# A change to a kernel

A Trainium2 kernel in Tile for eight cores. Each change is traced through the code before it is run; then its result is given, and at the end why.

## The inputs

From the reference program:

~~~python
kernel_name = 'mk_sandwich_d1_jaxref_r8_02f88b'
~~~

The reference program's inputs, by name, type and shape, before any split over the cores:

~~~text
L0_attn_x: bfloat16 [8, 512, 128]
L0_attn_W_in: bfloat16 [128, 128]
L0_attn_W_router: bfloat16 [4, 128]
L0_attn_W_kv: bfloat16 [256, 128]
L0_attn_W_beta: bfloat16 [128, 128]
L0_attn_b_beta: bfloat16 [4, 32]
L0_attn_W_q: bfloat16 [32, 128]
L0_attn_W_out: bfloat16 [128, 32]
L0_ffn_w1_w: bfloat16 [512, 128]
L0_ffn_w1_s: bfloat16 [512]
L0_ffn_w2_w: bfloat16 [512, 128]
L0_ffn_w2_s: bfloat16 [512]
L0_ffn_h1_w: bfloat16 [512, 512]
L0_ffn_h1_s: bfloat16 [512]
L0_ffn_h2_w: bfloat16 [512, 512]
L0_ffn_h2_s: bfloat16 [512]
L0_ffn_w3_w: bfloat16 [128, 512]
L0_ffn_w3_s: bfloat16 [128]
~~~

## The kernel

This version passes the check below. Parts that the changes do not touch are left out, as marked.

~~~python
import math
import numpy as np
import concourse.bass as bass
from concourse import mybir
from contextlib import ExitStack
from itertools import chain
dt = mybir.dt
A = mybir.AluOpType
F = mybir.ActivationFunctionType
AX = mybir.AxisListType.X
T = 512
NB = 4
NS = 32
WS = [88, 104, 104, 112, 104]
WO = [0, 88, 192, 296, 408]
NW = len(WS)
WM = max(WS)
G = 4
PC = 24
HD = 12
TAIL_SLOT = 150
LIMIT = ((340, 520, 700), (900, 900, 1400))
EARLY = 16
f32, f16, bf16 = dt.float32, dt.float16, dt.bfloat16
def input_shard_spec():
    return {"L0_attn_x": (("core_a", "core_b", "hbm"), None, None)}
def kernel(tc, ins, outs):
    nc = tc.nc
    x_in = ins["L0_attn_x"]
    g = lambda k: ins[k][:]
    V, S, PE, GP, SP = nc.vector, nc.scalar, nc.tensor, nc.gpsimd, nc.sync
    with ExitStack() as es:
        cst = es.enter_context(tc.sbuf_pool(name="cst", bufs=1))
        big = es.enter_context(tc.sbuf_pool(name="big", bufs=1))
        dram = es.enter_context(tc.tile_pool(name="dram", bufs=1, space=bass.MemoryType.DRAM))
        sps = es.enter_context(tc.psum_pool(name="sps", bufs=1))
        mps = es.enter_context(tc.psum_pool(name="mps", bufs=2))
        hps = es.enter_context(tc.psum_pool(name="hps", bufs=1))
        rps = [sps.tile([128, 512], f32, name=f"ps{k}")[:, 0:NS] for k in range(1)]
        def bank(dtype=f32, name="bank"):
            return mps.tile([128, 2048 // (4 if dtype == f32 else 2)], dtype, name=name, bufs=3 if name == "bank" else 2)
        def pbank(dtype=f32):
            return bank(dtype, "pbank")
        ET = mybir.EngineType
        ms = es.enter_context(ExitStack())
        ms.enter_context(tc.manual_schedule(engines={ET.PE, ET.Activation, ET.DVE, ET.SP, ET.Pool}))
        xs = big.tile([128, 4, 128], bf16, name="xs")
        xsrc = x_in[0].rearrange("(c p) d -> p c d", p=128)
        SP.dma_start(out=xs[:, 0], in_=xsrc[:, 0])
        misc = np.zeros((128, 128 + 120 + 122 + 1 + 16), np.float32)
        misc[:, 0:128] = np.eye(128)
        misc[:120, 128:248] = np.arange(120)[:, None] <= np.arange(120)[None, :]
        misc[:, 248:370] = np.arange(122)[None, :]
        misc[:, 370] = np.arange(128)
        misc[:, 371:387] = (np.arange(4)[None, :] < np.arange(4)[:, None]).reshape(1, 16)
        miscd = nc.inline_tensor(np.ascontiguousarray(misc))
        miscf = cst.tile([128, 387], f32, name="miscf")
        SP.dma_start(out=miscf[:, 0:128], in_=miscd[:, 0:128])
        GP.dma_start(out=miscf[:, 128:387], in_=miscd[:, 128:387])
        ident = miscf[:, 0:128]
        iotap = miscf[:, 370:371]
        trimask = miscf[:, 371:387]
        m16 = cst.tile([128, 370], f16, name="m16")
        ident16 = m16[:, 0:128]
        tri16 = m16[:, 128:248]
        iota0 = m16[:, 248:370]
        identb = cst.tile([128, 128], bf16, name="identb")
        Mt = [big.tile([128, WM // 2, 2, 128], f16, name=f"M{h}") for h in range(2)]
        hist = big.tile([128, 128, NS], f16, name="hist")
        histT = big.tile([128, 128, NS], f16, name="histT")
        Slast = big.tile([128, NS], f16, name="Slast")
        xres = big.tile([WM, NW, 128], bf16, name="xres")
        woT = big.tile([128, 128], f32, name="woT")
        w1s = big.tile([128, 1, 512], bf16, name="w1s")
        w2s = big.tile([128, 1, 512], bf16, name="w2s")
        h1s = big.tile([128, 4, 512], bf16, name="h1s")
        h2s = big.tile([128, 4, 512], bf16, name="h2s")
        w3s = big.tile([128, 4, 128], bf16, name="w3s")
        s3b = big.tile([128, 128], bf16, name="s3b")
        wkvT = big.tile([128, NB, 64], bf16, name="wkvT")
        wbT = big.tile([128, 128], bf16, name="wbT")
        bb = big.tile([128, 128], bf16, name="bb")
        qtok = big.tile([WM, NW, NS], f32, name="qtok")
        smh = big.tile([WM, NW, NB], f32, name="smh")
        act = big.tile([WM, NW, NB], f16, name="act")
        uw16 = big.tile([WM, NW, NB], f16, name="uw16")
        xtok = big.tile([WM, NW, 128], f16, name="xtok")
        mine = big.tile([WM, NW, 128], bf16, name="mine")
        halfm = big.tile([128, 4], f32, name="halfm")
        neghalf = big.tile([128, 4], f32, name="neghalf")
        V.memset(halfm[:], 0.5)
        V.memset(neghalf[:], -0.5)
        ebase = big.tile([128, 4], f32, name="ebase")
        V.memset(ebase[:], math.e)
        histf = hist[:].rearrange("p s i -> p (s i)").bitcast(f32)
        V.memset(histf[:, 0:1536], 0.0)
        V.memset(Slast[:], 0.0)
        warm = big.tile([128, 1], f32, name="warm")
        warm2 = big.tile([128, 1], f32, name="warm2")
        S.activation(warm2[:], halfm[:, 0:1], F.Gelu)
        zf = big.tile([128, 1], f32, name="zf")
        V.memset(zf[:], 0.0)
        def clear(a, b):
            S.copy(
                Mt[1][:, a:b].rearrange("p a b c -> p (a b c)").bitcast(f32),
                zf[:].to_broadcast([128, (b - a) * 128]),
            )
        clear(0, 6)
        clear(6, 12)
        GP.tensor_tensor(warm[:], halfm[:, 0:1], halfm[:, 0:1], op=A.pow)
        GP.memset(histf[:, 1536:2048], 0.0)
        scrA = [dram.tile([NB, W, 2, NS], f16, name=f"scrA{w}") for w, W in enumerate(WS)]
        scrB = [dram.tile([NB, W, 2, NS], f16, name=f"scrB{w}") for w, W in enumerate(WS)]
        hd = [dram.tile([128, 128, NS], f16, name=f"hd{k}") for k in range(2)]
        sv = {}
        def rsqrt(pool, var, P, n, nm, eps=1e-5):
            v = pool.tile([128, n], f32, name=nm + "v")
            r = pool.tile([128, n], f32, name=nm + "r")
            V.tensor_scalar(v[0:P], var, eps, None, op0=A.add)
            sv["pow"] = GP.tensor_tensor(r[0:P], v[0:P], neghalf[0:P, 0:n], op=A.pow)
            return r
        wk = es.enter_context(tc.sbuf_pool(name="wk", bufs=2))
        wk1 = es.enter_context(tc.sbuf_pool(name="wk1", bufs=1))
        rot = {
            nm: [wk1.tile([128, NS], f16, name=f"{nm}{k}") for k in range(4)] for nm in ("U", "dZ", "th", "ct")
        }
        pst = es.enter_context(tc.sbuf_pool(name="pst", bufs=1))
        es2 = es.enter_context(ExitStack())
        stp = es2.enter_context(tc.sbuf_pool(name="stp", bufs=2))
        pes = es.enter_context(ExitStack())
        pro = pes.enter_context(tc.sbuf_pool(name="pro", bufs=1))
        wnat = pro.tile([128, 5, 128], bf16, name="wnat")
        SP.dma_start(out=wnat[:, 0], in_=g("L0_attn_W_in")[:, :])
        SP.dma_start(out=wnat[0:32, 4], in_=g("L0_attn_W_q")[:, :])
        SP.dma_start(out=wnat[32:36, 4], in_=g("L0_attn_W_router")[:, :])
        SP.dma_start(out=xs[:, 1:4], in_=xsrc[:, 1:4])
        SP.dma_start(out=wnat[:, 1:3], in_=g("L0_attn_W_kv").rearrange("(a p) d -> p a d", p=128))
        SP.dma_start(out=wnat[:, 3], in_=g("L0_attn_W_beta")[:, :])
        SP.dma_start(out=bb[:], in_=g("L0_attn_b_beta").rearrange("n i -> (n i)").partition_broadcast(128))
        wout = pro.tile([128, 32], bf16, name="wout")
        SP.dma_start(out=wout[:], in_=g("L0_attn_W_out")[:, :])
        st = pro.tile([128, 4, 6], f32, name="st")
        mv = pro.tile([128, 4, 2], f32, name="mv")
        xh = pro.tile([128, 4, 128], f32, name="xh")
        xhT = pro.tile([128, 512], f32, name="xhT")
        th0 = xh[:].rearrange("p c d -> p (c d)")
        xp = pro.tile([128, 560], f32, name="xp")
        winT = pro.tile([128, 128], f32, name="winT")
        wrq = pro.tile([128, 36], f32, name="wrq")
        lg = pro.tile([WM, NW, 4], f32, name="lg")
        mx = pro.tile([WM, NW], f32, name="mx")
        sm = pro.tile([WM, NW, 4], f32, name="sm")
        sms = pro.tile([WM, NW], f32, name="sms")
        cmp = pro.tile([WM, NW, 4, 4], f32, name="cmp")
        eq = pro.tile([WM, NW, 4, 4], f32, name="eq")
        rk = pro.tile([WM, NW, 4], f32, name="rk")
        uw = pro.tile([WM, NW, 4], f32, name="uw")
        def moments(c0, c1):
            for c in range(c0, c1):
                V.bn_stats(st[:, c], xs[:, c])
            for c in range(c0, c1):
                V.bn_aggr(mv[:, c], st[:, c])
            return rsqrt(pro, mv[:, c0:c1, 1], 128, c1 - c0, f"rx{c0}")
        def normalize(E, c0, c1, rstd):
            for c in range(c0, c1):
                E.tensor_scalar(
                    xh[:, c], xs[:, c], mv[:, c, 0:1], rstd[:, c - c0 : c - c0 + 1], op0=A.subtract, op1=A.mult
                )
# ... lines 169 to 243 left out
        def tokens(w):
            pxk = bank()
            PE.transpose(pxk[0:WM, 0:128], xp[:, WO[w] : WO[w] + WM], ident)
            S.copy(xtok[:, w], pxk[0:WM, 0:128])
        win = {}
        def prep(w):
            W = WS[w]
            WG = W + 1
# ... lines 252 to 265 left out
            posA = wk.tile([WM, 4], f32, name="posA")
            V.tensor_tensor(posA[0:W], pc[0:W], act[0:W, w], op=A.mult)
            pcv = pcb[:, 0 : 4 * W].rearrange("p (n t) -> p n t", n=4)
            cm = wk.tile([1, 1], f32, name="cm")
            ci = wk.tile([1, 1], dt.int32, name="ci", bufs=3)
            V.tensor_reduce(cm[:], pcv[0:1, :, W - 1], axis=AX, op=A.max)
            Gm = wk1.tile([WM, 4, WM + 2], f16, name="Gm")
# ... lines 273 to 275 left out
            pos = wk.tile([128, 4 * WM], f16, name="pos")
# ... lines 277 to 298 left out
            xc = wk1.tile([128, 4 * WM], f16, name="xc")
            S.copy(xc[:, 0 : 2 * W], px[:, 0 : 2 * W])
            oh = wk.tile([128, 4, WM], f16, name="oh", bufs=4)
# ... lines 302 to 304 left out
            wc = wk.tile([WM, 2, 4], f32, name="wc")
# ... lines 306 to 320 left out
            wb = wk1.tile([WM, 2, 4, 32], f16, name="wb")
# ... lines 322 to 327 left out
            ksq = wk1.tile([WM, 4, 32], f32, name="ksq")
            S.activation(ksq[0:W], kv[:, :, 0], F.Square)
            yield (202, 0, 0)
            ss = wk.tile([WM, 4], f32, name="ss")
            V.tensor_reduce(ss[0:W], ksq[0:W], axis=AX, op=A.add)
            nrm = wk.tile([WM, 4], f32, name="nrm")
            GP.tensor_tensor(nrm[0:W], ss[0:W], halfm[0:W], op=A.pow)
            yield (202, 0, 0)
            zb = wk1.tile([WM, 128], f32, name="zb")
            V.tensor_tensor(zb[0:W], pk[0:W, 256:384], bb[0:W], op=A.add)
            yield (0, 200, 0)
            tA = wk1.tile([WM, 4, 2, 32], f16, name="tA")
            tB = wk1.tile([WM, 4, 2, 32], f16, name="tB")
# ... lines 341 to 357 left out
            kn = wk.tile([WM, 4, 32], f16, name="kn")
# ... lines 359 to 371 left out
            kncol = wk.tile([128, WM], f16, name="kncol")
            wkcol = wk.tile([128, WM], f16, name="wkcol")
            okcol = wk.tile([128, WM], f16, name="okcol")
            wcol = wk.tile([128, WM], f32, name="wcol")
            omw = wk.tile([128, WM], f32, name="omw")
# ... lines 377 to 384 left out
            d["bcb"] = wk.tile([128, WM, 2, NS], f16, name="bcb")
            d["KV"] = wk.tile([128, WM, NS], f16, name="KV")
# ... lines 387 to 392 left out
        def fetchb(w, a, b):
            SP.dma_start(
                out=win[w]["bcb"][:, a:b].rearrange("p t q i -> p (t q i)"),
                in_=scrA[w][:, a:b].rearrange("n t q i -> n (t q i)").unsqueeze(1).to_broadcast([4, 32, (b - a) * 64]),
            )
        def fetch(w, a, b):
            d = win[w]
            H = WS[w] // 2
            half = int(a >= H)
            if ("stg", half) not in d:
                d["stg", half] = stp.tile([128, WM // 2, 2, NS], f16, name="stg")
            SP.dma_start(
                out=d["stg", half][:, a - half * H : b - half * H].rearrange("p t q i -> p (t q i)"),
                in_=scrB[w][:, a:b].rearrange("n t q i -> n (t q i)").unsqueeze(1).to_broadcast([4, 32, (b - a) * 64]),
            )
        def build(w, a, b, kv=True):
            d = win[w]
            L = b - a
            H = WS[w] // 2
            half = int(a >= H)
            stg = d["stg", half][:, a - half * H : b - half * H]
            mc = stp.tile([128, PC, 2, NS], f16, name="mc")
# ... lines 415 to 425 left out
        def direct(E, a, b, z):
            d = win[0]
            stg = d["stg", 0]
            for n in range(4):
                sl = slice(32 * n, 32 * n + 32)
                E.tensor_tensor(
                    Mt[0][sl, a:b, z, sl],
                    stg[sl, a:b, 1],
                    d[("okcol", "wkcol")[z]][sl, a:b].unsqueeze(2).to_broadcast([32, b - a, NS]),
                    op=A.mult,
                )
                yield
        def idle(n, then=None):
            for k in range(n):
                yield then if k + 1 == n else None
        def spread(w, a, b):
            H = WS[w] // 2
            h = 0 if a < H else 1
            mc = win[w]["mc"][a]
            for n in range(4):
                sl = slice(32 * n, 32 * n + 32)
                SP.dma_start(out=Mt[h][sl, a - h * H : b - h * H, :, sl], in_=mc[sl, 0 : b - a])
        def pieces(w, half):
            W = WS[w]
            lo, hi = (0, W // 2) if half == 0 else (W // 2, W)
            return [(a, min(a + PC, hi)) for a in range(lo, hi, PC)]
        def step(w, s, last):
            d = win[w]
            W = WS[w]
            H = W // 2
            M = Mt[0][:, s] if s < H else Mt[1][:, s - H]
# ... lines 457 to 459 left out
            U, dZ, th, ct = (rot[nm][s % 4][:] for nm in ("U", "dZ", "th", "ct"))
            first = w == 0 and s == 0
            if first:
                PE.matmul(pt, ident16, d["KV"][:, s], start=True, stop=True)
# ... lines 464 to 472 left out
            else:
# ... lines 474 to 477 left out
                PE.matmul(pt, ident16, sv["ct"], start=False, stop=True)
            if s < W - 1 and not first:
                V.tensor_tensor(dZ, prev, bcb[:, s + 1, 1], op=A.mult)
            S.activation(th, pt, F.Tanh)
# ... lines 482 to 491 left out
        def busy(n, pd, cols=128):
            for _ in range(n):
                PE.matmul(
                    pd, ident16, ident16[:, 0:cols].unsqueeze(1).to_broadcast([128, 4, cols]), start=True, stop=True
                )
        def hbank():
            return hps.tile([128, 4, NB, NS], f32, name="ph", bufs=2)[:].rearrange("p j n i -> p (j n i)")
        def flush(w, a, b):
            SP.dma_start(out=hd[w % 2][a:b].rearrange("q p i -> p q i"), in_=hist[:, a:b])
        def stats(src, P):
            st_ = wk.tile([128, 6], f32, name="lnst")
            mv_ = wk.tile([128, 2], f32, name="lnmv")
            V.bn_stats(st_[0:P], src)
            yield 144, 0, 0
            V.bn_aggr(mv_[0:P], st_[0:P])
            yield 258, 0, 0
            return mv_[0:P, 0:1], rsqrt(wk, mv_[0:P, 1:2], P, 1, "ln")[0:P]
        def layernorm(src, dst, P, wait):
            mean, r_ = yield from stats(src, P)
            yield from idle(wait, (202, 0, 0))
            V.tensor_scalar(dst, src, mean, r_, op0=A.subtract, op1=A.mult)
        def layernorm_add(src, dst, P, add, wait):
            mean, r_ = yield from stats(src, P)
            yc = wk.tile([WM, 128], f32, name="yc")
            V.tensor_scalar(yc[0:P], src, mean, None, op0=A.subtract)
            yield from idle(wait, (260, 0, 0))
            V.scalar_tensor_tensor(dst, yc[0:P], r_, add, op0=A.mult, op1=A.add)
        def hload(w, a, b):
            SP.dma_start(out=histT[a:b], in_=hd[w % 2][a:b])
        def prods(P):
            return [pst.tile([128, NS // 2, NB, NS], f16, name=f"prod{k}")[0:P] for k in range(2)]
        def readout(w, sq):
            W = WS[w]
            oh = win[w]["oh"]
            prod = prods(WM)
            hf = histT[0 : W + 1].rearrange("p (n j) i -> p n j i", n=4)
            def gather(ph, j0, half):
                for n in (0, 1) if half == 0 else (2, 3):
                    PE.matmul(
                        ph[0:W, :, n], oh[0 : W + 1, n, 0:W], hf[:, n, j0 : j0 + 4], start=True, stop=True
                    )
            def newph():
                return hps.tile([128, 4, NB, NS], f32, name="ph", bufs=2)
            def accum(q):
                PE.matmul(
                    sq[0:W],
                    ident16[0:W, 0:W],
                    prod[(q % 8) // 4][0:W, q // 8 * 4 + q % 4].rearrange("p n i -> p (n i)"),
                    start=(q == 0),
                    stop=(q == 31),
                )
            pa = newph()
            gather(pa, 0, 0)
            gather(pa, 0, 1)
            yield 258, 0, 214
            for j0 in range(0, 32, 8):
                pb = newph()
                for q in range(6):
                    if q < 2:
                        gather(pb, j0 + 4, q)
                    elif q > 3 and j0 < 24:
                        if q == 4:
                            pa = newph()
                        gather(pa, j0 + 8, q - 4)
                    for j in ((j0 - 2,), (j0,), (j0 + 1, j0 - 1), (j0 + 2, j0 + 4), (j0 + 5,), (j0 + 3,))[q]:
                        if j >= 0:
                            accum(j)
                    if q < 4:
                        j = j0 + q
                        V.tensor_scalar(
                            prod[0][0:W, j0 // 2 + q], pa[0:W, q], qtok[0:W, w, j : j + 1], None, op0=A.mult
                        )
                    if q > 1:
                        j = j0 + 2 + q
                        S.activation(
                            prod[1][0:W, j0 // 2 + q - 2], pb[0:W, q - 2], F.Copy, scale=qtok[0:W, w, j : j + 1]
                        )
                    if q == 5:
                        yield (258, 0, 321) if j0 < 24 else (0, 0, 214)
                    else:
                        yield 258 * (q < 3), 251 * (q > 0), (321, 214, 214, 321, 321)[q]
            accum(30)
            accum(31)
            yield 0, 140, 0
        def readout_last(w, sq):
            W = WS[w]
            oh = win[w]["oh"]
            prod = prods(WM)
            hi = histT[:].rearrange("p x i -> p (x i)").rearrange("p (i x) -> p i x", i=NS)
            for a in range(4):
                pt = pbank(f16) if a % 2 else hbank().bitcast(f16)
                for b in range(8):
                    PE.transpose(pt[:, b * 128 : b * 128 + 128], hist[:, :, a * 8 + b], ident16)
                    if b % 4 == 3 and a + b > 3:
                        yield
                (S.copy if a == 1 else V.tensor_copy)(hi[:, a * 8 : a * 8 + 8].rearrange("p i x -> p (i x)"), pt[:])
            hf = hi[0 : W + 1].rearrange("p i (n j) -> p n j i", n=4)
            phs = []
            def gather(q):
                ph = (pbank() if q % 2 else hbank()).rearrange("p (j n i) -> p j n i", j=4, n=NB)
                phs.append(ph)
                for n in range(4):
                    PE.matmul(
                        ph[0:W, :, n], oh[0 : W + 1, n, 0:W], hf[:, n, q * 4 : q * 4 + 4], start=True, stop=True
                    )
            for q in range(3):
                gather(q)
            for q in range(8):
                ph = phs[q]
                pr = prod[q // 4][0:W, q % 4 * 4 : q % 4 * 4 + 4]
                qs = qtok[0:W, w, q * 4 : q * 4 + 4]
                if q in (1, 4, 6):
                    for j in range(4):
                        S.activation(pr[:, j], ph[0:W, j], F.Copy, scale=qs[:, j : j + 1])
                else:
                    V.tensor_tensor(
                        pr.rearrange("p j n i -> p j (n i)"),
                        ph[0:W].rearrange("p j n i -> p j (n i)"),
                        qs.unsqueeze(2).to_broadcast([W, 4, 128]),
                        op=A.mult,
                    )
                if q + 3 < 8:
                    gather(q + 3)
                for j in range(4):
                    PE.matmul(
                        sq[0:W],
                        ident16[0:W, 0:W],
                        pr[:, j].rearrange("p n i -> p (n i)"),
                        start=(q == 0 and j == 0),
                        stop=(q == 7 and j == 3),
                    )
                yield
        def ffn(W, z):
            p1, p2 = bank(), bank()
            sl_ = wk1.tile([128, 4 * WM], f32, name="sl_")
            ha = wk.tile([128, 4 * WM], f16, name="ha")
            rr = [slice(m * W, (m + 1) * W) for m in range(4)]
            hh = [slice(0, 2 * W), slice(2 * W, 4 * W)]
            for m in range(4):
                PE.matmul(p1[:, rr[m]], w1s[:, 0, m * 128 : (m + 1) * 128], z[:, 0:W], start=True, stop=True)
            yield (0, 224, 350)
            for m in range(4):
                PE.matmul(p2[:, rr[m]], w2s[:, 0, m * 128 : (m + 1) * 128], z[:, 0:W], start=True, stop=True)
            S.activation(sl_[:, hh[0]], p1[:, hh[0]], F.Tanh, scale=0.5)
            yield (0, 224, 0)
            S.activation(sl_[:, hh[1]], p1[:, hh[1]], F.Tanh, scale=0.5)
            yield (285, 0, 0)
            for r in hh:
                V.scalar_tensor_tensor(sl_[:, r], sl_[:, r], 1.0, p1[:, r], op0=A.add, op1=A.mult)
                yield (285, 0, 0)
            for r in hh:
                V.scalar_tensor_tensor(ha[:, r], sl_[:, r], 0.5, p2[:, r], op0=A.mult, op1=A.mult)
                yield (285, 0, 0) if r is hh[0] else (0, 0, 350)
            for wt in (h1s, h2s):
                hb = wk.tile([128, 4 * WM], f16, name="hb")
                pab = (bank(), bank())
                def mm(m, kk):
                    PE.matmul(
                        pab[m // 2][:, rr[m % 2]],
                        wt[:, kk, m * 128 : (m + 1) * 128],
                        ha[:, rr[kk]],
                        start=(kk == 0),
                        stop=(kk == 3),
                    )
                for m in range(4):
                    for kk in range(4):
                        mm(m, kk)
                    if m == 2:
                        S.activation(hb[:, hh[0]], pab[0][:, hh[0]], F.Gelu)
                    yield (0, 224 * (m == 1), 350) if m < 3 else (0, 224, 0)
                S.activation(hb[:, hh[1]], pab[1][:, hh[0]], F.Gelu)
                yield (0, 0, 350)
                ha = hb
            return ha
        def ffn_last(W, z):
            sl_ = wk1.tile([128, 4 * WM], f32, name="sl_")
            ha = wk.tile([128, 4 * WM], f16, name="ha")
            rr = [slice(m * W, (m + 1) * W) for m in range(4)]
            hh = [slice(0, 2 * W), slice(2 * W, 4 * W)]
            p1 = (pbank(), pbank())
            p2 = (hbank(), hbank())
            for wt, pp in ((w1s, p1), (w2s, p2)):
                for m in range(4):
                    PE.matmul(
                        pp[m // 2][:, rr[m % 2]], wt[:, 0, m * 128 : (m + 1) * 128], z[:, 0:W], start=True, stop=True
                    )
            busy(2, bank())
            for h in range(2):
                S.activation(sl_[:, hh[h]], p1[h][:, hh[0]], F.Tanh, scale=0.5)
                V.scalar_tensor_tensor(sl_[:, hh[h]], sl_[:, hh[h]], 1.0, p1[h][:, hh[0]], op0=A.add, op1=A.mult)
                V.scalar_tensor_tensor(ha[:, hh[h]], sl_[:, hh[h]], 0.5, p2[h][:, hh[0]], op0=A.mult, op1=A.mult)
            for wt in (h1s, h2s):
                hb = wk.tile([128, 4 * WM], f16, name="hb")
                pab = (bank(), bank()) if wt is h1s else (pbank(), pbank())
                order = [(m, kk) for m in (0, 2) for kk in (0, 1)]
                for m in range(4):
                    order += [(m, kk) for kk in range(2 - m % 2 * 2, 4)]
                for m, kk in order:
                    PE.matmul(
                        pab[m // 2][:, rr[m % 2]],
                        wt[:, kk, m * 128 : (m + 1) * 128],
                        ha[:, rr[kk]],
                        start=(kk == 0),
                        stop=(kk == 3),
                    )
                for h in range(2):
                    S.activation(hb[:, hh[h]], pab[h][:, hh[0]], F.Gelu)
                ha = hb
            yield
            return ha
        def post(w):
            W = WS[w]
            wait = 3 if w + 2 < NW else 2
            sq = bank()[:, 0:128]
            yield from (readout if w + 1 < NW else readout_last)(w, sq)
            sg = wk1.tile([WM, 128], f32, name="sg")
            s2 = wk1.tile([WM, 128], f32, name="s2")
            S.activation(s2[0:W], sq[0:W], F.Square)
            s2v = s2[0:W].rearrange("p (n i) -> p n i", n=4)
            yield (202, 140, 0)
            V.tensor_tensor(s2v, s2v, smh[0:W, w].unsqueeze(2).to_broadcast([W, 4, 32]), op=A.mult)
            S.activation(sg[0:W], sq[0:W], F.Tanh, scale=0.5)
            yield (202, 0, 0)
            V.scalar_tensor_tensor(sg[0:W], sg[0:W], 1.0, s2[0:W], op0=A.add, op1=A.mult)
            yield None
            if w + 2 < NW:
                yield (0, 138, 187)
            po = bank()
            PE.transpose(po[:, 0:W], sg[0:W], ident[0:W, 0:W])
            oT = wk1.tile([128, WM], f32, name="oT")
            S.copy(oT[:, 0:W], po[:, 0:W])
            yield None
            if w + 2 < NW:
                yield (0, 0, 426)
            py = bank()
            PE.matmul(py[0:W, 0:128], oT[:, 0:W], woT[:], start=True, stop=True)
            if w + 1 == NW:
                busy(8, hbank())
            yield (198, 0, 0)
            x1 = wk.tile([WM, 128], f32, name="x1")
            yield from layernorm_add(py[0:W, 0:128], x1[0:W], W, xres[0:W, w], wait)
            yield (198, 0, 0)
            xh2 = wk.tile([WM, 128], f16, name="xh2")
            yield from layernorm(x1[0:W], xh2[0:W], W, wait)
            if w + 1 == NW:
                yield "ffn"
            else:
                yield None
            pz = bank(f16)
            PE.transpose(pz[:, 0:W], xh2[0:W], ident16[0:W, 0:W])
            z = wk.tile([128, WM], f16, name="z")
            S.copy(z[:, 0:W], pz[:, 0:W])
            yield (0, 0, 350)
            ha = yield from (ffn if w + 1 < NW else ffn_last)(W, z)
            pf = bank()
            for kk in range(4):
                PE.matmul(
                    pf[0:W, 0:128], ha[:, kk * W : (kk + 1) * W], w3s[:, kk], start=(kk == 0), stop=(kk == 3)
                )
            yield (198, 0, 0)
            yield from layernorm_add(pf[0:W, 0:128], mine[0:W, w], W, x1[0:W], wait)
        def ffn_weights():
            for nm, t_ in (("w1", w1s), ("w2", w2s), ("h1", h1s), ("h2", h2s), ("w3", w3s)):
                SP.dma_start_transpose(out=t_[:], in_=g(f"L0_ffn_{nm}_w")[:, :])
        def scales_load():
            sc = pro.tile([128, 4, 512], bf16, name="sc")
            for k, nm in enumerate(("w1", "w2", "h1", "h2")):
                SP.dma_start(out=sc[:, k], in_=g(f"L0_ffn_{nm}_s").partition_broadcast(128))
            SP.dma_start(out=s3b[:], in_=g("L0_ffn_w3_s").partition_broadcast(128))
            return sc
        def ffn_scales(w):
            for k, t_ in (((0, w1s), (1, w2s)), ((2, h1s), (3, h2s)))[w]:
                for kk in range(t_.shape[1]):
                    for q in (0, 256):
                        GP.tensor_tensor(
                            t_[:, kk, q : q + 256], t_[:, kk, q : q + 256], sc[:, k, q : q + 256], op=A.mult
                        )
            for q in range(4 if w == 0 else 0):
                GP.tensor_tensor(w3s[:, q], w3s[:, q], s3b[:], op=A.mult)
        posts = []
        def run(*gens):
            for g_ in gens:
                for _ in g_:
                    pass
        def loads(w):
            while "early" not in sv:
                yield
            for p in pieces(w, 1):
                yield from build(w, *p)
                spread(w, *p)
            while w + 1 < NW and not win.get(w + 1, {}).get("ready"):
                yield
            if w + 1 < NW:
                W1 = WS[w + 1]
                fetch(w + 1, 0, W1 // 2)
                fetchb(w + 1, 0, W1)
                if w < 2:
                    ffn_scales(w)
                if w == 0:
                    zeros(0, slice(4, 5))
                    zeros(1, slice(4, 5))
                yield from idle(5)
                for p in pieces(w + 1, 0):
                    yield from build(w + 1, *p)
                fetch(w + 1, W1 // 2, W1)
        def zeros(h, n):
            for a in list(range(0, WM // 2, 12))[n] if h == 0 else (WS[0] // 2,):
                b = min(a + 12, WM // 2)
                GP.memset(Mt[h][:, a:b].rearrange("p a b c -> p (a b c)").bitcast(f32), 0.0)
        def go(gen, n):
            for _ in range(n):
                next(gen, None)
        def pace(gen, n):
            while next(gen, posts) is not posts:
                go(gen, n - 1)
                yield
        ffn_weights()
        sc = scales_load()
        r0 = moments(0, 1)
        V.tensor_copy(identb[:], ident)
        zeros(0, slice(0, 2))
        pwt = bank(bf16)
        PE.transpose(pwt[:, 0:128], wnat[:, 0], identb[:])
        S.copy(winT[:], pwt[:, 0:128])
        normalize(V, 0, 1, r0)
        pj0, pj1, pj2 = project(0, 1), project(1, 2), project(2, 4)
        go(pj0, 1)
        pwq = pbank(bf16)
        PE.transpose(pwq[:, 0:36], wnat[0:36, 4], identb[0:36, 0:36])
        V.tensor_copy(m16[:], miscf[:, 0:370])
        V.tensor_scalar(wrq[:], pwq[:, 0:36], 0.5, None, op0=A.mult)
        go(pj0, 3)
        r1 = moments(1, 4)
        V.memset(xp[:, 512:560], 0.0)
        run(pj0)
        ro0, ro1, ro2 = route(0, 1), route(1, 2), route(2, NW)
        go(ro0, 1)
        clear(12, 18)
        clear(18, 21)
        tokens(0)
        go(ro0, 10)
        clear(21, 27)
        clear(27, 33)
        zeros(0, slice(2, 4))
        GP.memset(Mt[1][:, 33 : WS[0] // 2].rearrange("p a b c -> p (a b c)").bitcast(f32), 0.0)
        normalize(V, 1, 3, r1)
        W = WS[0]
        H0 = W // 2
        WG = W + 1
# ... lines 841 to 856 left out
        posA = wk.tile([WM, 4], f32, name="posA")
        V.tensor_tensor(posA[0:W], pc[0:W], act[0:W, 0], op=A.mult)
        pos = wk.tile([128, 4 * WM], f16, name="pos")
        S.copy(pos[:, 0 : 4 * W], pcb[:, 0 : 4 * W])
        go(pj1, 1)
        Gm = wk1.tile([WM, 4, WM + 2], f16, name="Gm")
# ... lines 863 to 873 left out
        xc = wk1.tile([128, 4 * WM], f16, name="xc")
        V.tensor_copy(xc[:, 0 : 2 * W], px[0][:, 0 : 2 * W])
        S.copy(xc[:, 2 * W : 4 * W], px[1][:, 0 : 2 * W])
        oh = wk.tile([128, 4, WM], f16, name="oh", bufs=4)
        cm = wk.tile([1, 1], f32, name="cm")
        ci = wk.tile([1, 1], dt.int32, name="ci", bufs=3)
# ... lines 880 to 907 left out
        ksq = wk1.tile([WM, 4, 32], f32, name="ksq")
        S.activation(ksq[0:W], kv[:, :, 0], F.Square)
        zb = wk1.tile([WM, 128], f32, name="zb")
        V.tensor_tensor(zb[0:W], pk[0:W, 256:384], bb[0:W], op=A.add)
        ss = wk.tile([WM, 4], f32, name="ss")
        V.tensor_reduce(ss[0:W], ksq[0:W], axis=AX, op=A.add)
        nrm = wk.tile([WM, 4], f32, name="nrm")
# ... lines 915 to 917 left out
        wc = wk.tile([WM, 2, 4], f32, name="wc")
        V.tensor_copy(wc[0:W], pw[0:W])
        tA = wk1.tile([WM, 4, 2, 32], f16, name="tA")
        tB = wk1.tile([WM, 4, 2, 32], f16, name="tB")
        S.mul(tB[0:W, :, 0], kv[:, :, 1], -1.0)
        wb = wk1.tile([WM, 2, 4, 32], f16, name="wb")
# ... lines 924 to 938 left out
        wcol = wk.tile([128, WM], f32, name="wcol")
        omw = wk.tile([128, WM], f32, name="omw")
# ... lines 941 to 945 left out
        kn = wk.tile([WM, 4, 32], f16, name="kn")
# ... lines 947 to 954 left out
        kncol = wk.tile([128, WM], f16, name="kncol")
        wkcol = wk.tile([128, WM], f16, name="wkcol")
        okcol = wk.tile([128, WM], f16, name="okcol")
        d.update(kncol=kncol, wkcol=wkcol, okcol=okcol, wcol=wcol, omw=omw, mc={})
        d["bcb"] = wk.tile([128, WM, 2, NS], f16, name="bcb")
        d["KV"] = wk.tile([128, WM, NS], f16, name="KV")
        d["stg", 0] = stp.tile([128, WM // 2, 2, NS], f16, name="stg")
        NB0, ND = 8, 12
        stg0 = d["stg", 0]
        kn32 = wk.tile([128, ND], f32, name="kn32", bufs=1)
        def rows(dst, src, a, b):
            for t in range(a, b):
                for n in range(4):
                    PE.matmul(
                        dst[32 * n : 32 * n + 32, t * 64 : t * 64 + 64],
                        ident16[0:NB0, t : t + 1].to_broadcast([NB0, 32]),
                        src[0:NB0, n].rearrange("p q i -> p (q i)"),
                        start=True,
                        stop=True,
                    )
        def evac(dst, src, a, b):
            S.copy(dst[:, a:b].rearrange("p t q i -> p (t q i)"), src[:, a * 64 : b * 64])
        pA, pB = bank(), hbank()
        ptk = pbank(f16)
        rows(pA, tA, 0, 2)
        evac(d["bcb"], pA, 0, 2)
        PE.transpose(ptk[:, 0:W], kn[0:W].rearrange("p n i -> p (n i)"), ident16[0:W, 0:W])
        rows(pB, tB, 0, 4)
        S.mul(kncol[:, 0:W], ptk[:, 0:W], -1.0)
        S.mul(kn32[:], ptk[:, 0:ND], -1.0)
        pB4 = pB.rearrange("p (t q i) -> p t q i", q=2, i=NS)
        V.tensor_tensor(
            d["KV"][:, 0:2],
            pB4[:, 0:2, 0],
            kncol[:, 0:2].unsqueeze(2).to_broadcast([128, 2, NS]),
            op=A.mult,
        )
        evac(stg0, pB, 0, 4)
        V.memset(wkcol[:, 0:1], 0.0)
        V.tensor_tensor(wkcol[:, 1:W], kncol[:, 1:W], wcol[:, 0 : W - 1], op=A.mult)
        V.tensor_tensor(okcol[:, 0:NB0], kncol[:, 0:NB0], wkcol[:, 0:NB0], op=A.subtract)
        run(direct(V, 1, 2, 1))
        run(direct(GP, 2, 4, 1))
        mid = H0 - PC
        fetchb(0, NB0, mid)
        fetch(0, NB0, mid)
        fetch(0, mid, H0)
        fetchb(0, mid, H0)
        def early():
            def kvcol(t):
                S.activation(d["KV"][:, t], stg0[:, t, 0], F.Copy, scale=kn32[:, t : t + 1])
            p1 = prep(1)
            d0 = win[0]
            zs = chain(*[direct(V, a, a + 2, 0) for a in range(2, ND, 2)])
            for s in range(ND - 2):
                if s == 6:
                    tokens(1)
                if s == 0:
                    rows(pA, tA, 2, 4)
                    evac(d["bcb"], pA, 2, 4)
                if s in (0, 2):
                    rows(pB, tB, 4 + s, 6 + s)
                    evac(stg0, pB, 4 + s, 6 + s)
                    run(direct(GP, 4 + s, 6 + s, 1))
                elif s in (1, 3):
                    rows(pA, tA, 3 + s, 5 + s)
                    evac(d["bcb"], pA, 3 + s, 5 + s)
                if s == 2:
                    V.tensor_tensor(okcol[:, NB0 : WS[0]], kncol[:, NB0 : WS[0]], wkcol[:, NB0 : WS[0]], op=A.subtract)
                if s == 4:
                    run(direct(GP, NB0, ND, 1))
                    run(build(0, ND, mid, False))
                    spread(0, ND, mid)
                    run(build(0, mid, H0))
                    fetch(0, H0, WS[0])
                    spread(0, mid, H0)
                    fetchb(0, H0, WS[0])
                    sv["early"] = True
                    for w in range(NW):
                        SP.dma_start(out=xres[0 : WS[w], w], in_=x_in[0, WO[w] : WO[w] + WS[w]])
                kvcol(s + 2)
                go(zs, 2 if s else 4)
                go(ro1, 2 if s > 4 else 1)
                if s > 6:
                    next(p1)
                if s == ND - 3:
                    for a in range(ND, mid, 4):
                        V.tensor_tensor(
                            d0["KV"][:, a : a + 4],
                            stg0[:, a : a + 4, 0],
                            kncol[:, a : a + 4].unsqueeze(2).to_broadcast([128, 4, NS]),
                            op=A.mult,
                        )
                yield
            run(zs)
            for _ in p1:
                go(ro1, 1)
                yield
            run(ro1)
            for n in range(4):
                V.tensor_scalar(oh[:, n, 0 : WS[0]], pos[:, n * WS[0] : (n + 1) * WS[0]], iotap, None, op0=A.is_equal)
                yield
        def rest():
            yield from pj2
            for w in range(2, NW):
                tokens(w)
                yield
            for _ in range(6):
                next(ro2)
                yield
            wo4 = pro.tile([128, 4, 32], bf16, name="wo4")
            V.tensor_copy(wo4[:], wout[:].unsqueeze(1).to_broadcast([128, 4, 32]))
            yield
            pwo = bank(bf16)
            PE.transpose(pwo[:, 0:128], wo4[:].rearrange("p a b -> p (a b)"), identb[:])
            V.tensor_copy(woT[:], pwo[:, 0:128])
            yield
            GP.memset(mine[:].rearrange("p w d -> p (w d)"), 0.0)
            yield from pace(ro2, 2)
        posts.append(rest())
        sv.update(S1=Slast[:])
        cost = {}
        ahead = {}
        def window0(s, pr):
            slots = 2 - int(next(pr, 0) is None)
            for g_ in list(posts[:slots] if s >= 7 else ()):
                if next(g_, posts) is posts:
                    posts.remove(g_)
        def side(w, s, pr):
            used = [0, 0, 0]
            def offer(g_, key=None):
                need = cost.get(g_) or (0, 0, 0)
                if any(used) and any(u + n > l for u, n, l in zip(used, need, LIMIT[w + 1 == NW])):
                    return True
                r = next(g_, posts)
                cost[g_] = r if isinstance(r, tuple) else None
                for k in range(3):
                    used[k] += need[k]
                return r is not posts
            offer(pr)
            todo = (posts if s >= HD else posts[:-1])[:2]
            for g_ in todo if w + 1 < NW else todo + todo * (s % 4 == 0 and len(todo) == 1):
                if g_ in posts and not offer(g_):
                    posts.remove(g_)
            if w + 2 < NW and s >= WS[w] // 2 - EARLY:
                g_, k = ahead.get(w + 2) or (prep(w + 2), 0)
                if k < 24:
                    offer(g_)
                    k += 1
                ahead[w + 2] = g_, k
        for w in range(NW):
            W = WS[w]
            H = W // 2
            UN = H + (12 if w + 1 == NW else 0)
            ld = loads(w)
            pr = early() if w == 0 else ahead[w + 1][0] if w + 1 in ahead else prep(w + 1) if w + 1 < NW else iter(())
            for s in range(UN):
                if s == H - 1:
                    run(pr, ld)
                    if w == 0:
                        run(*posts)
                        posts.clear()
                step(w, s, s == UN - 1)
                if s % 8 == 7 and w + 1 < NW:
                    flush(w, s - 7, s + 1)
                next(ld, None)
                if w:
                    side(w, s, pr)
                else:
                    window0(s, pr)
                if s == H - 6:
                    cnt = nc.values_load(win[w]["ci"][0:1, 0:1], min_val=0, max_val=W)
            if w + 1 < NW:
                flush(w, H - H % 8, H + 1)
                hload(w, 0, H + 1)
                for p in pieces(w + 1, 0):
                    spread(w + 1, *p)
            PE.addr_align(256, offset=(TAIL_SLOT - (43 if w + 1 < NW else 43 + G) * ((W - UN) // G)) % 256, max_nops=0)
            pd = pbank()[:, 0:480] if w + 1 == NW else None
            with ExitStack() as nest:
                for s0 in range(UN, W, G):
                    nest.enter_context(tc.If(cnt > s0))
                    for s in range(s0, s0 + G):
                        step(w, s, s == s0 + G - 1)
                        if w + 1 == NW:
                            busy(1, pd, 120)
            sv.update(S1=Slast[:], S2=None)
            if w + 1 < NW:
                flush(w, H + 1, W + 1)
                hload(w, H + 1, W + 1)
                posts.append(post(w))
        pes.close()
        es2.close()
        evp = es.enter_context(tc.sbuf_pool(name="evp", bufs=1))
        def send(cc, every, w0, w1):
            (recv,) = cc.sems
            cc.remote_dma_broadcast_einops(
                every[:].rearrange("p r w d -> p r (w d)"),
                mine[:, w0:w1].rearrange("p w d -> p (w d)"),
                remote_sem=recv,
                repeat="R p f -> S p R f",
            )
            cc.wait_inc(recv, 16, acquire=[every[:]])
        def store(every, w0, w1):
            for w in range(w0, w1):
                SP.dma_start(
                    out=outs[0][:, WO[w] : WO[w] + WS[w]].rearrange("b p d -> p b d"),
                    in_=every[0 : WS[w], :, w - w0],
                )
        L = NW - 1
        every0 = evp.tile([WM, 8, L, 128], bf16, name="every0")
        every1 = evp.tile([WM, 8, 1, 128], bf16, name="every1")
        groups = [list(range(8))]
        tail = post(L)
        next(tail)
        with tc.collective(replica_groups=groups, shared_outs=[every0[:]], sems=1) as cc:
            for k, _ in enumerate(chain(*posts)):
                if k < 10 or k % 2:
                    next(tail, None)
            while next(tail) != "ffn":
                pass
            send(cc, every0, 0, L)
        store(every0, 0, L)
        with tc.collective(replica_groups=groups, shared_outs=[every1[:]], sems=1) as cc:
            run(tail)
            send(cc, every1, L, NW)
        store(every1, L, NW)
        ms.close()
~~~

## The check

Each version is built for the chip and then run in the instruction-level simulator with its race detector on. The run must end, and the outputs must be finite and agree with the reference within bounds. A version can fail by a data race, a semaphore race, a deadlock, NaN or inf, wrong values, a read of memory that it has not written, or a refusal by the build. The simulator fills memory that was never written with NaN and refuses most reads of bytes that still belong to an earlier tile. Tile gives a tile its slot at its first write; tiles of one tag take their slots in the order in which the code first writes them, while other ready work may be reordered; a deadlock over slots is found when the kernel is built.

## Change 1, to the kernel above

~~~diff
--- before.py
+++ after.py
@@ -19,7 +19,7 @@
 PC = 24
 HD = 12
 TAIL_SLOT = 150
-LIMIT = ((340, 520, 700), (900, 900, 1400))
+LIMIT = ((340, 520, 700), (340, 520, 700))
 EARLY = 16
 f32, f16, bf16 = dt.float32, dt.float16, dt.bfloat16
 def input_shard_spec():
@@ -633,9 +633,8 @@
             for m in range(4):
                 PE.matmul(p2[:, rr[m]], w2s[:, 0, m * 128 : (m + 1) * 128], z[:, 0:W], start=True, stop=True)
             S.activation(sl_[:, hh[0]], p1[:, hh[0]], F.Tanh, scale=0.5)
-            yield (0, 224, 0)
+            yield (285, 224, 0)
             S.activation(sl_[:, hh[1]], p1[:, hh[1]], F.Tanh, scale=0.5)
-            yield (285, 0, 0)
             for r in hh:
                 V.scalar_tensor_tensor(sl_[:, r], sl_[:, r], 1.0, p1[:, r], op0=A.add, op1=A.mult)
                 yield (285, 0, 0)
@@ -701,7 +700,7 @@
             return ha
         def post(w):
             W = WS[w]
-            wait = 3 if w + 2 < NW else 2
+            wait = 3 if w + 2 < NW else 1
             sq = bank()[:, 0:128]
             yield from (readout if w + 1 < NW else readout_last)(w, sq)
             sg = wk1.tile([WM, 128], f32, name="sg")
@@ -1092,8 +1091,8 @@
                     used[k] += need[k]
                 return r is not posts
             offer(pr)
-            todo = (posts if s >= HD else posts[:-1])[:2]
-            for g_ in todo if w + 1 < NW else todo + todo * (s % 4 == 0 and len(todo) == 1):
+            todo = (posts if s >= (HD if w + 1 < NW else 9) else posts[:-1])[:2]
+            for g_ in todo if w + 1 < NW else todo[::-1] + todo[1:] * (s % 3 == 0):
                 if g_ in posts and not offer(g_):
                     posts.remove(g_)
             if w + 2 < NW and s >= WS[w] // 2 - EARLY:
~~~

### Trace

1. The diff, hunk by hunk:
 - `LIMIT[1]` drops from (900, 900, 1400) to (340, 520, 700). It is read only by `offer` in the last window.
 - `ffn` loses one yield between the second `Tanh` on `sl_` and the first `scalar_tensor_tensor`. Tags: `sl_`, banks `p1`, `p2`.
 - `post`: `wait` becomes 1 for w=3 and w=4. This feeds `idle`; tags `lnr`, `yc`, `lnmv`.
 - `side`: in window 4 `post(3)` may start at s=9, order is newest first, and there is an extra offer to `todo[1:]` when s%3==0.

2. The merged yield. The order is Tanh half 0, yield (285, 224, 0), Tanh half 1, then the V instructions on `sl_[:, r]`. No instruction is added or reordered within the generator. V reads what S wrote to the same tile, so a tracked dependency orders them. The next segment holds one S and one V instruction, matching the tuple.

3. Is `idle(1, then)` sound? With n=1, k=0 gives `k + 1 == n`, so one yield of `then`. V next reads `r_`, written by `GP.tensor_tensor(... A.pow)`. The yield never provided that ordering; the tile dependency does. V may only stall longer.

4. Does `post(3)` starting at s=9 meet `histT` or `prod` still in use by `post(2)`? `hload(3, 0, H+1)` is emitted at the end of window 3's main loop, so `post(2)`'s gathers must be emitted before it. `post(2)` receives offers at s=12..55 of window 3, at most 44, and its readout has 1+24+1 = 26 yields. Window 3 still uses `LIMIT[0]`. Its only change is the shorter ffn of an older post, which lies after that post's readout and asks for no more V in the segment where it already needed 285. The start at 9 follows both `hload` calls in program order.

5. Slots when `post(3)` is in readout. `sq` holds one of three `bank` slots. `post(2)` needs at most two: `p1, p2`, or one `pab` pair after both are read. Total 3. `ph` is used by `post(3)` alone with pa and pb: 2 of 2. `x1`, `yc`, `lnr`, `lnmv`: one per post, 2 slots.

6. Can `post(3)` overtake `post(2)`, so both sit in ffn? Two ffns would need four banks and two `sl_` with bufs=1. `pr` is `iter(())`, so `used` is zero and `post(3)`, offered first, is never refused. After readout it has about 13 yields before ffn: 202, 202, None, None, 198, 144, 258, 202, 198, 144, 258, 202, None. That is some 39 offers.

7. What does `post(2)` get meanwhile? It is alone for s=0..8: nine offers. From s=9, its segments without V cost mostly fit: 224+251=475 under 520, 350+321=671 under 700. Its V segments (285, 258, 202) fit when `post(3)` asks 0 V: after the q=3 and q=4 yields, two of six, about eight in the readout, and again beside the None yields. Even if `post(2)` had only finished readout at window 3's end, after nine steps it would lack about six V segments before ffn and four inside. Ten are covered by the eight plus those near the Nones, before `post(3)` reaches ffn. Left then is `pf`, one bank: 1+2=3. With the more likely 30 to 44 steps done there is a wide margin. The exact start depends on `prep`'s costs (partly left out).

8. The extra offer: at s%3==0 `post(3)` is tried again, with `if g_ in posts` guarding removal. Two 258 segments exceed 340 and are refused. With one post left `todo[1:]` is empty. For s<9 `posts[:-1]` excludes `post(3)`, so no duplicate.

9. The tail. `readout_last` writes `histT` after `next(tail)`, at the tail's next advance. Is `post(3)`'s readout emitted? It has 55 sure offers at s=9..63 against 26. Its whole length is about 60, leaving few yields. `while next(tail) != "ffn"` needs the marker not consumed in the chain loop. The tail reaches it after roughly 26 calls; the chain loop makes all of the first ten and then every second, so over 40 leftover yields would be needed. Banks: leftover `pab` pair plus the tail's `sq` is 3.

10. Two engines on one PSUM bank: the Trainium skill (PSUM page) makes that an error. Each post's banks are separate live tiles, and interleaving does not share them.

11. Weighing: the riskiest new access is the `p1`/`sl_` write of `post(3)`'s ffn beside `post(2)`. It is closed by the nine solo steps and the zero-V segments `258 * (q < 3)`. No fault is certain on the printed lines; the forecast is a pass.

Verdict before the run: it passes the check (chance of passing: 85 in 100).

### Result

The version deadlocked.

~~~text
concourse.bass_interp.DeadlockException: Deadlock detected!
Tile sl__6824 (needed by I-6845, InstActivation from kernel.py::635) is waiting for a slot of tag 'sl_' (without tag= or offset=, a tile's tag is its name) of pool 'wk1' (bufs=1); all of that tag's slots are held by sl__6785.
If the tiles on a line above must be live at the same time, raise bufs= for their tag or give some of them another tag.
Core 0, ins I-6852, InstActivation from kernel.py::481 deadlocked waiting for instruction I-6845, InstActivation from kernel.py::635 to start in instruction I-6852
Core 0, ins I-6853, InstActivation from kernel.py::482 deadlocked waiting for instruction I-6852, InstActivation from kernel.py::481 to start in instruction I-6853
Core 0, ins I-6854, InstTensorTensor from kernel.py::484 deadlocked waiting for instruction I-6852, InstActivation from kernel.py::481 to complete in instruction I-6854
Core 0, ins I-6855, InstTensorScalarPtr from kernel.py::488 deadlocked waiting for instruction I-6852, InstActivation from kernel.py::481 to complete in instruction I-6855
Core 0, ins I-6855, InstTensorScalarPtr from kernel.py::488 deadlocked waiting for instruction I-6853, InstActivation from kernel.py::482 to complete in instruction I-6855
Core 0, ins I-6855, InstTensorScalarPtr from kernel.py::488 deadlocked waiting for instruction I-6854, InstTensorTensor from kernel.py::484 to start in instruction I-6855
Core 0, ins I-6856, InstTensorScalarPtr from kernel.py::642 deadlocked waiting for instruction I-6855, InstTensorScalarPtr from kernel.py::488 to start in instruction I-6856
Core 0, ins I-6859, InstTensorLoad from kernel.py::1125 deadlocked waiting for instruction I-6853, InstActivation from kernel.py::482 to start in instruction I-6859
Core 0, ins I-6861, InstTensorLoad from kernel.py::1125 deadlocked waiting for instruction I-6856, InstTensorScalarPtr from kernel.py::642 to start in instruction I-6861
Core 0, ins I-6871, InstMatmult from kernels/tile_ow
~~~

## Trying a fix

Tag `sl_` of `wk1` has one slot. Message line 1 says that I-6845, the first `Tanh` of an `ffn` (line 635), needs it while `sl__6785` holds it. A later message line puts I-6856, line 642 of another `ffn`, behind I-6855, hence behind I-6845. The load at line 1125 fixes the time: s=H-6. In window 4, `post(3)` starts at s=9 and its `Tanh` needs 42 resumptions. Steps 9..45 offer 37, and s%3==0 up to 13 more. The new `todo[::-1] + todo[1:] * (s % 3 == 0)` thus brings it beside `post(2)`. The message is cut at its end. A second `sl_` slot would still leave `pab` plus `p1, p2`, four of three `bank` slots, so the patch makes `post` keep each ffn behind the older post's end, under any offer order.

~~~diff
--- before.py
+++ after.py
@@ -737,4 +737,6 @@
             else:
                 yield None
+            while w and sv.get("done") != w - 1:
+                yield None
             pz = bank(f16)
             PE.transpose(pz[:, 0:W], xh2[0:W], ident16[0:W, 0:W])
@@ -750,4 +752,5 @@
             yield (198, 0, 0)
             yield from layernorm_add(pf[0:W, 0:128], mine[0:W, w], W, x1[0:W], wait)
+            sv["done"] = w
         def ffn_weights():
             for nm, t_ in (("w1", w1s), ("w2", w2s), ("h1", h1s), ("h2", h2s), ("w3", w3s)):
~~~

The younger post parks holding no bank and no `sl_`, and its empty cost lets `post(2)` advance at every step. About 18 resumptions remain at s=46, so it ends near s=63. `post(3)` then leaves about 22 for the chain loop, where the tail gets about 17 of the 28 that reach its marker. Banks peak at two plus the tail's `sq`. The gate opens for the tail because the chain ends first. The remaining risk is an overlap elsewhere in the changed emission order. Chance of passing: 86 in 100.

The patched version gave wrong values.

~~~text
AssertionError: relative error 9.725790e-02 > 2e-2
assert 0.09725790240866637 < 0.02
~~~

### A second try, on top of the first

The run shows that the first fault, the slot of `sl_`, is gone and another, which the deadlock hid, now shows. The error 9.73e-02 against 2e-2 names no line, so the cause is inferred. `readout` of `post(w-1)` reads `histT`, and `hload(w, 0, H + 1)` overwrites it. A gather emitted later reads the newer window, with no race. Step 4 counts 44 offers against 26, but omits refusals: most readout segments ask 258 of 340, and `post(1)` is offered first. Counting back from `post(2)`'s first `Tanh` at s=45 of window 4, it had likely made only about 18 calls when that window began. The merged (285, 224, 0) likely shifted the offers. A repair must emit the rest of the readout before `hload`, and likewise before `readout_last` writes `histT`.

~~~diff
--- before.py
+++ after.py
@@ -704,4 +704,5 @@
             sq = bank()[:, 0:128]
             yield from (readout if w + 1 < NW else readout_last)(w, sq)
+            sv["read"] = w
             sg = wk1.tile([WM, 128], f32, name="sg")
             s2 = wk1.tile([WM, 128], f32, name="s2")
@@ -1129,4 +1130,6 @@
             if w + 1 < NW:
                 flush(w, H - H % 8, H + 1)
+                while w and sv.get("read") != w - 1:
+                    next(posts[-1])
                 hload(w, 0, H + 1)
                 for p in pieces(w + 1, 0):
@@ -1168,4 +1171,6 @@
         every1 = evp.tile([WM, 8, 1, 128], bf16, name="every1")
         groups = [list(range(8))]
+        while sv.get("read") != L - 1:
+            next(posts[-1])
         tail = post(L)
         next(tail)
~~~

At both places `posts[-1]` is the post whose readout must be complete, so the loops end after at most 26 calls and every gather precedes the overwriting of `histT`. Draining adds no bank beyond the `sq` already held and the two `ph` tiles; an older ffn holds two more, three `bank` slots in all. The main risk is that the wrong values come from elsewhere, since the message names no line and the offers in window 3 rest partly on left-out costs. Chance of passing: 62 in 100.

The patched version passed the check.

The pass confirms that the readouts had to be emitted before `histT` is overwritten. It does not show which drain mattered, nor that the merged yield "likely shifted the offers"; that and the 18 calls lean on left-out costs. Nor is it shown that the deadlock had hidden the second fault: the gate of the first try delays the ffn of a younger post, whose V needs may then have slowed the next readout. Not run on a chip, the patch cures both faults for the check. "At most 26 calls" should be 27. "About 18 resumptions remain" misassigns line 642; `post(2)` has 21. Ffn overlap and `LIMIT` during drains are given up.

## Why change 1 failed

The first try names the overlap rightly but reverses the posts. I-6856 comes straight after the step's I-6855, so it belongs to the first post to put work out in `side`: `post(3)`, offered first and never refused. It had overtaken and held `sl_`, and I-6845 is the first `Tanh` of `post(2)`.

The rule comes from the code: the manual schedule keeps the written order of each engine, so the last read of a one-slot tile must not be written behind work on its own engine that waits for the next tile's first write, or for what that write holds up on its engine. Before the change, `post(2)` was offered first and V had 900, where 285 beside 258 (543) fits. Under 340 it is refused.

The second rule: a read of `histT` gets what the last write before it in the written order put there. Nothing but the pace of the offers kept the readout of `post(w-1)` ahead of `hload(w, 0, H + 1)`. The drains now fix that order, and the `done` gate keeps the ffns apart.

On a chip. The build stops while the instructions are being ordered, so no program exists and nothing reaches a chip.

The trace in hindsight. Step 7 went wrong on the deadlock. Step 6 had named the exact condition, two ffns on `sl_` with bufs=1, and step 7 closed it on an estimate: "Ten are covered by the eight plus those near the Nones". "The more likely 30 to 44 steps done" was assumed, although the 44 of step 4 are offers, made after `offer(pr)` under a limit of 340, and not advances.

Step 4 made the same slip for `histT`. It stated the right condition, that the gathers of `post(2)` must be emitted before `hload(3, 0, H+1)`, and met it with 44 offers against 26 yields. The wrong values of the first try, and the pass once the readouts were drained, show that such a count is no proof.

Step 6 allowed "some 39 offers" before the ffn but left the speed-up out. s=9 to 46 gives `post(3)` 38 first offers and 13 extra ones. Its two line 642 reads fall in advances 45 and 46, so seven or eight accepted extras put such a read at s=46.

Step 6 also lists 202 where `layernorm_add` yields `(260, 0, 0)`. Step 8 weighed only the refusal of two 258 segments and duplicates, not the extras that would be accepted. Step 11's "closed by the nine solo steps" falls with step 7.

Comparing the V needs against 340 would have shown that the older post could be starved while the newer was never refused its first offer.

To carry over. When a change reorders or tightens the budget between interleaved generators under a manual schedule, count accepted advances of each, extra offers included, up to its first write and last read of every tag that lacks slots for all of them at once, and up to its last read of every buffer that the main loop rewrites. An offer that the budget may refuse is not progress.
